# A change to a kernel

A Trainium2 kernel in raw Bass. Each change is traced through the code before it is run; then its result is given, and at the end why.

## The inputs

The reference program's inputs, by name, type and shape:

~~~text
L0_attn_x: float32 [4, 1024, 512]
L0_attn_norm1_w: float32 [512]
L0_attn_wq: float32 [512, 256]
L0_attn_wk: float32 [512, 256]
L0_attn_wv: float32 [512, 512]
L0_attn_w_ig: float32 [512, 8]
L0_attn_b_ig: float32 [8]
L0_attn_w_fg: float32 [512, 8]
L0_attn_b_fg: float32 [8]
L0_attn_w_og: float32 [512, 512]
L0_attn_mh_w: float32 [512]
L0_attn_w_out: float32 [512, 512]
L0_attn_norm2_w: float32 [512]
L0_attn_w_gate: float32 [512, 2048]
L0_attn_w_up: float32 [512, 2048]
L0_attn_w_down: float32 [2048, 512]
L0_ffn_lut: float32 [16]
L0_ffn_gate_idx: int32 [1376, 512]
L0_ffn_up_idx: int32 [1376, 512]
L0_ffn_down_idx: int32 [512, 1376]
~~~

## The kernel

This version passes the check below. Parts that the changes do not touch are left out, as marked.

~~~python
import concourse.bass as bass
from concourse import mybir
from contextlib import ExitStack
import numpy as np
P = 128
D = 512
KT = D // P
H = 8
DQ = 32
DV = 64
VS = DV + 1
G = 2
HG = H // G
BATCH, SEQ = 4, 1024
TOK = 512
NB = TOK // P
HALVES = SEQ // TOK
# ... lines 18 to 20 left out
NM = FF // P
# ... lines 22 to 39 left out
def plan(kind):
    first, end = span_of(kind)
# ... lines 42 to 79 left out
    def __init__(self, sem, per_pass, names, credit=0, ahead=0):
        self.sem, self.per_pass, self.names, self.credit, self.ahead = sem, per_pass, names, credit, ahead
# ... lines 82 to 84 left out
        b, half = at
# ... lines 86 to 93 left out
    def __init__(self, sem, per_pass, names, early, credit=0):
# ... lines 95 to 103 left out
class Tiles:
    def __init__(self, sems, per_pass, done):
        self.gate = Steps(sems["pe_gate"], per_pass, ["done"], credit=done)
        self.up = Steps(sems["pe_up"], per_pass, ["done"], credit=2 + done)
        self.down = Steps(sems["pe_down"], per_pass, ["done"], credit=2 + done)
        self.tanh = Steps(sems["act_tanh"], per_pass, ["done"], credit=done)
        self.hid = Steps(sems["act_hid"], per_pass, ["hi"], credit=done)
        self.gated = Steps(sems["vec_gate"], per_pass, ["done"], credit=1 + done)
        self.hm = Steps(sems["vec_hm"], per_pass, ["done"], credit=1 + done)
        self.low = Steps(sems["pool_hid"], per_pass, ["lo"], credit=1 + done)
def program(nc, x, w_attn, w_gates, norm1, b_gates, mh_w, norm2, w_mlp, lut, idx, out):
# ... lines 115 to 117 left out
    with ctx:
        def sb(name, shape, dt=f32):
            return ctx.enter_context(nc.sbuf_tensor(name, shape, dt))
        def sem(name):
            return ctx.enter_context(nc.semaphore(name))
        mlp_parts = nc.dram_tensor("mlp_parts", (NM, P, 6 * D), f32, kind="Internal").ap()
        ghost_parts = nc.dram_tensor("ghost_parts", (NFP, P, 6 * D), f32, kind="Internal").ap()
# ... lines 125 to 127 left out
        mlp_rows = nc.dram_tensor("mlp_rows", (BATCH * SEQ, D), f32, kind="Internal").ap()
        WQ = [sb(f"qk_w_{s}", [P, KT, D], f32r) for s in ("hi", "lo")]
        with nc.sbuf_tensor("look_w", [P, 16, D], f32) as look_w:
# ... lines 131 to 133 left out
        WVO = [sb(f"vo_w_{s}", [P, 2, KT, D], f32r) for s in ("hi", "lo")]
        WO = [sb(f"out_w_{s}", [P, KT, D], f32r) for s in ("hi", "lo")]
# ... lines 136 to 140 left out
        W3 = sb("gud", [P, 2, 3, 2, D], f32r)
        XN = [sb(f"xn_{i}", [P, NB, D]) for i in range(2)]
        XH = [[sb(f"act{i}_{s}", [P, KT, TOK], f32r) for s in ("hi", "lo")] for i in range(2)]
        th = sb("th", [P, TOK])
        hm = sb("hm", [P, TOK])
        HH = [sb(f"hidden_{s}", [P, TOK], f32r) for s in ("hi", "lo")]
# ... lines 147 to 170 left out
        mv = sb("mv", [P, NB, 2])
        ve = sb("ve", [P, NB])
        rs = sb("rs", [P, NB])
# ... lines 174 to 211 left out
        ACC = [ctx.enter_context(nc.psum_tensor(f"acc{i}", [P, D], f32)) for i in range(NB)]
        GB = ctx.enter_context(nc.psum_tensor("gate_bank", [P, TOK], f32))
        UB = ctx.enter_context(nc.psum_tensor("up_bank", [P, TOK], f32))
        A = ctx.enter_context(nc.psum_tensor("bank_a", [P, TOK], f32))
        B = ctx.enter_context(nc.psum_tensor("bank_b", [P, TOK], f32))
        AB = [B, A]
# ... lines 218 to 222 left out
        mlp_lo = [sem(f"mlp_lo_{s}") for s in ("gu", "dn")]
        st_gu = [sem(f"st_gu{i}") for i in range(2)]
        st_dn = [sem(f"st_dn{i}") for i in range(2)]
        vec_copy = sem("vec_copy")
        ld_xt = [sem(f"ld_xt{i}") for i in range(2)]
        st_xt = sem("st_xt")
# ... lines 229 to 234 stand in the diff
        ld_wv = [sem(f"ld_wv{i}") for i in range(2)]
        ld_vo = [sem(f"ld_vo{i}") for i in range(2)]
        st_vo = sem("st_vo")
        ld_idx = [sem(f"ld_idx{i}") for i in range(2)]
# ... lines 239 to 243 left out
        st_x1 = sem("st_x1")
        st_mlp = [sem(f"st_mlp{i}") for i in range(2)]
# ... lines 246 to 254 left out
        sp_passed = sem("sp_passed")
# ... lines 256 to 272 left out
        act_hoT = Steps(sem("act_hoT"), NB, ["hi"])
        act_h2T = Steps(sem("act_h2T"), NB, ["hi"])
        act_xT = Steps(sem("act_xT"), NB, ["hi"], ahead=NB)
# ... lines 276 to 279 left out
        vec_unit = FirstAhead(sem("vec_unit"), UNITS, ["masked", "weights", "before", "heads", "update", "state"], 1)
        vec_norm = Steps(sem("vec_norm"), NB, ["size", "floor", "inverse", "divided", "squares", "sums", "mean", "scaled", "gated"])
        vec_hoT = Steps(sem("vec_hoT"), NB, ["lo"])
        vec_x1 = Steps(sem("vec_x1"), NB, ["x1", "stats", "mv", "ms", "ms2"])
# ... lines 284 to 291 stand in the diff
        pool_mx = Steps(sem("pool_mx"), NB, ["done"], credit=1)
        act_qbd = Steps(sem("act_qbd"), UNITS, ["h0", "h1", "h2", "h3"])
        pool_vw = Steps(sem("pool_vw"), UNITS, ["done"])
        pool_norm = Steps(sem("pool_norm"), NB, ["root"])
        pool_x1 = Steps(sem("pool_x1"), NB, ["root"])
        pool_ln = Steps(sem("pool_ln"), 1, ["root", "root1"], ahead=1)
        vec_rest = Steps(sem("vec_rest"), 2 * NB, ["done"], credit=1 - BATCH * HALVES * 2 * NB)
# ... lines 299 to 308 left out
        MLP = Tiles(tile_sems, NM, 0)
        GHO = Tiles(tile_sems, NF, BATCH * HALVES * (NM - NF))
        POOL_CONSTS = 14
        IDENT_DONE = 3
        FIRST, SECOND, TAIL = (0, 0), (0, 1), (BATCH, 0)
        def here(at, place):
            return isinstance(at[0], int) and at == place
        def previous(at):
            return at[0], at[1] - 1
        def looks(at):
            return here(at, TAIL) or not isinstance(at[0], int)
# ... lines 320 to 334 left out
        pair = look_w[:, 4:6, :]
# ... lines 336 to 362 left out
        def xt_bank(at, i):
            return AB[i % 2] if here(at, PRE) else ACC[2 + i % 2] if here(at, FIRST) else (B, A, GB, UB)[i]
        def ho_bank(at, i):
            return A if not here(at, FIRST) else GB if i < NB - 1 else ACC[3]
        def raw_w(kind, k):
            return XN[1][:, k, :] if kind == 1 else raw_gu[:, k // 2, (k % 2) * D:(k % 2 + 1) * D]
        def w_part(s, kind):
            return WQ[s] if kind == 0 else WVO[s][:, kind - 1, :, :] if kind < 3 else WO[s]
        def loads(of, at, t):
            b, half = at
            if of is MLP:
                return b * (NM * 16) + ((half * NM + t) // 2 + 1) * 16
            done = BATCH * HALVES * (NM - NF) // 2
            return b * (NF * 16) + (done + (half * NF + t) // 2 + 1) * 16
        def slot(of, at, t):
            return (at[1] * (NM if of is MLP else NF) + t) % 2
        PRE = (0, -1)
        def tiles_left(e, steps, at):
            if not here(at, FIRST):
                e.wait_ge(steps.sem, steps.before(previous(at)))
        def wait(e, steps, at, k, name="done"):
            e.wait_ge(steps.sem, steps.of(at, k, name))
# ... lines 385 to 390 stand in the diff
                sp.sem_inc(ld_dn[z], 16 * NM // 2)
            for dst, src in ((n1[:], norm1), (lt[:], lut), (n2[:], norm2), (gb[:], b_gates), (mhb[:], mh_w)):
                sp.dma_start(dst, src).then_inc(ld_const, 16)
            sp.dma_start(raw_dn[:, 0:KT * 2 * H], w_gates).then_inc(ld_wg, 16)
            def load_w(kind):
                for z in range(2):
                    dst = XN[1][:, 2 * z:2 * z + 2, :].rearrange("p k n -> p (k n)") if kind == 1 else raw_gu[:, z, :]
# ... lines 398 to 402 left out
            def reload_vo(kind):
                for s in range(2):
                    sp.dma_start(w_part(s, kind).rearrange("p k n -> p (k n)").bitcast(f32), vo_parts[kind - 1, s])\
                        .then_inc(ld_vo[kind - 1], 16)
# ... lines 407 to 409 left out
            def store_gu(m):
                z = m % 2
                sp.wait_ge(mlp_lo[0], m + 1)
                sp.dma_start(mlp_parts[m, :, 0:4 * D], W3[:, z, 0:2, :, :].rearrange("p g z n -> p (g z n)").bitcast(f32))\
                    .then_inc(st_gu[z], 16)
            def store_dn(m):
                z = m % 2
                sp.wait_ge(mlp_lo[1], m + 1)
                sp.dma_start(mlp_parts[m, :, 4 * D:6 * D], W3[:, z, 2, :, :].rearrange("p z n -> p (z n)").bitcast(f32))\
                    .then_inc(st_dn[z], 16)
            def load_gu(of, at, t):
                z = slot(of, at, t)
                sp.wait_ge(of.up.sem, of.up.of(at, t, "done") - 2)
                src = (mlp_parts if of is MLP else ghost_parts)[t, :, 0:4 * D]
                sp.dma_start(W3[:, z, 0:2, :, :].rearrange("p g z n -> p (g z n)").bitcast(f32), src).then_inc(ld_gu[z], 16)
            def load_dn(of, at, t):
                z = slot(of, at, t)
                sp.wait_ge(of.down.sem, of.down.of(at, t, "done") - 2)
                src = (mlp_parts if of is MLP else ghost_parts)[t, :, 4 * D:6 * D]
                sp.dma_start(W3[:, z, 2, :, :].rearrange("p z n -> p (z n)").bitcast(f32), src).then_inc(ld_dn[z], 16)
            def rows_of(array, first):
                rows = array[first:first + TOK, :] if isinstance(first, int) else array[bass.ds(first, TOK), :]
                return rows.rearrange("(i p) n -> p i n", p=P)
            def load_next(at):
                b, half = at
                nxt = ((b * HALVES + half + 1) % (BATCH * HALVES)) * TOK
                sp.dma_start(XN[1 - half][:], rows_of(x, nxt)).then_inc(ld_x[1 - half], 16)
            def store_chunk(at, n):
                sp.wait_ge(ghost_lo, count(at, PER_PAIR, n + 1))
                sp.sem_inc(sp_passed, 1)
                sp.dma_start(part_of(ghost_parts, at, n, 2 * D), pair.rearrange("p z n -> p (z n)")).then_inc(st_w, 16)
            def store_xt(n, parts):
                for s in range(2):
                    src = parts[s][:, :, :].rearrange("p k n -> p (k n)").bitcast(f32)
                    if isinstance(n, int):
                        dst = xt_parts[n, s]
                    else:
                        dst = xt_parts[bass.ds(n, 1), s].rearrange("a p n -> (a p) n")
                    sp.dma_start(dst, src).then_inc(st_xt, 16)
            def load_xt(n, s):
                dst = XH[n % 2][s][:, :, :].rearrange("p k n -> p (k n)").bitcast(f32)
# ... lines 451 to 460 left out
            wait(sp, vec_ln, FIRST, 0, f"xn{NB - 1}")
            load_mlp(0)
            wait(sp, vec_xT, FIRST, NB - 1, "lo")
            store_xt(1, XH[1])
            wait(sp, vec_x1, FIRST, NB - 1, "x1")
            sp.dma_start(rows_of(x1_rows, 0), XN[0][:]).then_inc(st_x1, 16)
            sp.wait_ge(mlp_lo[1], 1)
            load_mlp(1)
            sp.wait_ge(st_vo, 64)
            wait(sp, pe_o, SECOND, NB - 1)
            for m in (2, 3, 4):
                load_mlp(m)
            def tiles(at):
                b, half = at
# ... lines 475 to 484 stand in the diff
                        if t:
                            store_dn(t - 1)
                        if 2 <= t and t + 3 < NM:
                            load_mlp(t + 3)
                    elif t + 1 < NM:
                        load_gu(MLP, mb, t + 1)
                    elif here(at, TAIL):
                        sp.wait_ge(st_w, (BATCH - 1) * 16 * PER_PAIR)
                        load_gu(GHO, at, 0)
                    else:
# ... lines 495 to 500 stand in the diff
                            reload_vo(1)
                        upto = uppers_by(kind, t) if t == NM - 1 else uppers_by(kind, t - 1) if t else 0
                        while stored < upto:
                            store_chunk(at, stored)
                            stored += 1
                        if t == NM - 1 and kind < 2:
                            pair_stored(sp, at, stored - 1)
                            sp.sem_inc(sp_passed, 1)
                            reload_vo(2)
                    if here(at, TAIL):
                        continue
                    if t == 8:
                        wait(sp, vec_norm, at, NB - 1, "gated")
                        sp.sem_inc(sp_passed, 1)
                        load_next(at)
                    if t == 11:
                        wait(sp, vec_x1, at, NB - 1, "x1")
                        sp.sem_inc(sp_passed, 1)
                        sp.dma_start(rows_of(x1_rows, (b * HALVES + half) * TOK), XN[half][:]).then_inc(st_x1, 16)
                if here(at, TAIL):
                    return
                if here(at, SECOND):
                    store_dn(NM - 1)
                    reload_vo(1)
                    reload_vo(2)
                    for z in range(2):
# ... lines 527 to 549 stand in the diff
                for t in range(NF):
                    if t + 1 < NF:
                        load_gu(GHO, at, t + 1)
                    elif n + 1 < len(blocks):
                        load_gu(GHO, blocks[n + 1], 0)
# ... lines 555 to 557 left out
                    if t in (1, 2) and n + 1 < len(blocks):
                        if t == 1 and n:
                            wait(sp, GHO.up, blocks[n - 1], NF - 1)
                        elif t == 1:
                            wait(sp, MLP.up, (BATCH, -1), NM - 1)
                        load_xt(n + 1, t - 1)
                    if t == 3:
                        if n:
                            wait(sp, vec_out, blocks[n - 1], NB - 1)
                            sp.dma_start(rows_of(out, (n - 1) * TOK), rest[1 - half]).then_inc(st_out[1 - half], 16)
                        else:
                            wait(sp, vec_out, (BATCH, -1), NB - 1)
                            sp.dma_start(rows_of(mlp_rows, (BATCH * HALVES - 1) * TOK), XN[0][:]).then_inc(st_mlp[0], 16)
                    if t == 4:
                        sp.wait_ge(st_out[half], 16 * (n // 2 + 1))
                        sp.dma_start(rest[half], rows_of(x, n * TOK)).then_inc(ld_rest[0], 16)
                    if t == 5:
                        sp.wait_ge(vec_rest.sem, vec_rest.before(at))
                        sp.dma_start(rest[2], rows_of(x1_rows, n * TOK)).then_inc(ld_rest[1], 16)
                    if t == 6:
                        if n == 0:
                            for z in range(2):
                                sp.wait_ge(st_mlp[z], 16 * BATCH)
                        sp.dma_start(rest[3], rows_of(mlp_rows, n * TOK)).then_inc(ld_rest[2], 16)
            last = blocks[-1]
            for i in range(NB):
                first = (BATCH * HALVES - 1) * TOK + i * P
                wait(sp, vec_out, last, i)
                sp.dma_start(out[first:first + P, :], rest[last[1]][:, i, :]).then_inc(st_out[last[1]], 16)
# ... lines 587 to 589 left out
        def _(pe):
            pe.sem_inc(pe_unit.sem, 1)
            pe.sem_inc(MLP.up.sem, 2)
            pe.sem_inc(MLP.down.sem, 2)
            def split(dst, lhs, rhs, first=True, last=True):
                for k, (l, r) in enumerate(zip(lhs, rhs)):
                    for n, (a, c) in enumerate(((0, 0), (0, 1), (1, 0))):
                        mm = pe.matmul(dst, l[a], r[c], start=first and k == 0 and n == 0,
                                       stop=last and k == len(lhs) - 1 and n == 2)
                return mm
            def pair(t, *ix):
                return (t[0][ix], t[1][ix])
            S_ = slice(None)
            def toks(i):
                return slice(i * P, (i + 1) * P)
            def proj(at, n):
                kind, i = n // NB, n % NB
                if i == 0:
                    if here(at, FIRST):
                        pe.wait_ge(vec_w, (kind + 2) * KT)
                    elif kind and looks(at):
                        pe.wait_ge(ld_vo[kind - 1], at[0] * 64 + (32 * at[1] - 32))
                if n < 2:
                    wait(pe, vec_xT, previous(at), NB - 2 + n, "lo")
# ... lines 614 to 622 left out
            def transposes(dst, srcs, stage):
                for k, s in enumerate(srcs):
                    mm = pe.transpose(dst[:, k * P:(k + 1) * P], s, ident[:])
                mm.then_inc(stage.sem, 1)
            def q_k_T(at, i):
# ... lines 628 to 630 left out
                else:
                    tiles_left(pe, MLP.gated, at)
                    if here(at, SECOND):
                        wait(pe, vec_hoT, FIRST, NB - 2, "lo")
                transposes(GB, [qn[:, i % 2, g * P:(g + 1) * P] for g in range(G)]
                           + [kn[:, i, g * P:(g + 1) * P] for g in range(G)], pe_qkT)
            def unit_1(at, u):
# ... lines 638 to 646 left out
                elif u >= 4 and u % 2 == 1 or u == 3:
                    wait(pe, vec_hoT, at, u // 2 - 1, "lo")
# ... lines 649 to 661 left out
            def unit_2(at, u):
# ... lines 663 to 667 left out
                for h in range(HG):
                    c = (j * H + g * HG + h) * VS
                    mm = pe.matmul(pick(at, u, A, ACC[0])[:, h * P:h * P + VS], pick(at, u, ct, ct2)[:, h, :], va[:, c:c + VS], start=True, stop=True)
                mm.then_inc(pe_unit.sem, 1)
# ... lines 672 to 677 left out
            def ho_T(at, i):
# ... lines 679 to 681 left out
                elif i and i < NB - 1:
                    wait(pe, vec_hoT, at, i - 1, "lo")
                f = hn[:, :, :].rearrange("p h d -> p (h d)")
                transposes(ho_bank(at, i), [f[:, k * P:(k + 1) * P] for k in range(KT)], pe_hoT)
            def out_proj(at, i):
                wait(pe, vec_hoT, at, NB - 1, "lo")
# ... lines 688 to 695 left out
                split((ACC[i] if here(at, FIRST) else AB[i % 2])[:], [pair(XH[at[1]], S_, k, toks(i)) for k in range(KT)],
                      [pair(WO, S_, k, S_) for k in range(KT)]).then_inc(pe_out.sem, 1)
# ... lines 698 to 707 left out
            def x_T(at, i, src):
                wait(pe, vec_ln, at, 0, f"xn{i}")
                if here(at, PRE) or here(at, FIRST):
                    if i >= 2:
                        wait(pe, vec_xT, at, i - 2, "lo")
                elif i < 2:
                    wait(pe, vec_h2S, at, i + 2, "scaled")
                else:
                    wait(pe, MLP.gated if i == 2 else MLP.hm, previous(at), NM - 1)
                transposes(xt_bank(at, i), [src[:, i, k * P:(k + 1) * P] for k in range(KT)], pe_xT)
            def gate(of, at, t, act, stage=None):
                z = slot(of, at, t)
                if of is MLP and here(at, FIRST):
                    pe.wait_ge(mlp_lo[0], t + 1)
                else:
                    pe.wait_ge(ld_gu[z], loads(of, at, t))
# ... lines 724 to 727 left out
                if t == 0:
                    if of is MLP:
                        wait(pe, vec_h2T, at, NB - 1, "lo")
                        if not stage:
                            wait(pe, vec_xT, at, NB - 1, "lo")
                    elif here(at, TAIL):
                        wait(pe, vec_xT, previous(at), NB - 1, "lo")
                    else:
                        n = (at[0] - BATCH) * HALVES + at[1]
                        pe.wait_ge(ld_xt[n % 2], 32 * ((n + 1) // 2))
                    pe.sem_inc(pe_passed, 1)
                split(GB[:], [(W3[:, z, 0, 0, toks(k)], W3[:, z, 0, 1, toks(k)]) for k in range(KT)],
                      [pair(act, S_, k, S_) for k in range(KT)]).then_inc(of.gate.sem, 1)
            def up(of, at, t, act, stage=None):
# ... lines 742 to 746 left out
                split(UB[:], [(W3[:, z, 1, 0, toks(k)], W3[:, z, 1, 1, toks(k)]) for k in range(KT)],
                      [pair(act, S_, k, S_) for k in range(KT)]).then_inc(of.up.sem, 1)
            def down(of, at, t, last):
                z = slot(of, at, t)
                if t == 0:
                    pe.wait_ge(vec_out.sem, vec_out.before(at))
                    if here(at, FIRST):
                        wait(pe, vec_h2S, at, NB - 1, "scaled")
                if of is MLP and here(at, FIRST):
# ... lines 756 to 764 stand in the diff
                    pe.wait_ge(vec_w, KT)
                wait(pe, vec_xT, previous(at), NB - 1, "lo")
                tiles_left(pe, MLP.hm, at)
                for k in range(KT):
                    pe.matmul(UB[0:4 * H, :], WG[:, k, :, :], XH[at[1]][0][:, k, :], start=k == 0, stop=False)
                    mm = pe.matmul(UB[0:2 * H, :], WG[:, k, 0, :], XH[at[1]][1][:, k, :], start=False, stop=k == KT - 1)
                mm.then_inc(pe_gates.sem, 1)
                if not isinstance(at[0], int):
                    down(MLP, previous(previous(at)), NM - 1, NM - 1)
                proj(at, 0)
                wait(pe, act_gates, at, 0, "logits")
                pe.sem_inc(pe_passed, 1)
                for i in range(NB):
                    mm = pe.transpose(UB[:, i * 4 * H:(i + 1) * 4 * H], gts[:, toks(i)], ident[0:4 * H, 0:4 * H])
                mm.then_inc(pe_gates.sem, 1)
                proj(at, 1)
                if here(at, SECOND):
# ... lines 782 to 784 left out
                if here(at, SECOND):
# ... lines 786 to 790 left out
                pe.sem_inc(pe_passed, 1)
                for i in range(NB):
                    mm = pe.transpose(UB[0:40, toks(i)], gt[:, i, :], ident[:])
                mm.then_inc(pe_gates.sem, 1)
# ... lines 795 to 797 left out
                for n in range(5, 9):
                    proj(at, n)
                    if n == 6 and here(at, SECOND):
# ... lines 801 to 804 left out
                pe.sem_inc(pe_passed, 1)
                for i in range(NB):
                    pe.transpose(UB[:, i * RW:(i + 1) * RW], rwe[0:RW, toks(i)], ident[0:RW, 0:RW])
                for g in range(G):
                    c = NB * RW + g * NB
                    mm = pe.matmul(UB[:, c:c + NB], rep[:, g * HG:(g + 1) * HG, :], rwe[0:H, P - 1::P],
                                   start=True, stop=True)
                mm.then_inc(pe_gates.sem, 1)
                for n in range(9, 12):
                    proj(at, n)
            def tiles(at):
                mb = previous(at)
                act = XH[mb[1] % 2]
                stage = None if here(at, TAIL) else at
                fill = {}
                if stage:
# ... lines 821 to 828 left out
                    fill[9, 0] = [(out_proj, 1)]
                    fill[9, 1] = [(out_proj, 2)]
                    fill[9, 2] = [(out_proj, 3)]
                    fill[10, 0] = [(h2_T, 0), (h2_T, 1)]
# ... lines 833 to 838 stand in the diff
                    for f, a in fill.get((t, 1), []):
                        f(at, a)
                    if stage and t == NM - 1:
                        for i in range(NB):
                            x_T(at, i, XN[1 - at[1]])
                    if t:
                        down(MLP, mb, t - 1, NM - 1)
# ... lines 846 to 848 left out
            for i in range(NB):
                x_T(PRE, i, XN[0])
# ... lines 851 to 861 left out
                        x_T(FIRST, 2 * (u - 4) + i, xn_first)
            front(SECOND)
            tiles(SECOND)
            with pe.Fori(1, BATCH) as b:
# ... lines 866 to 872 stand in the diff
                at = (BATCH + n // HALVES, n % HALVES)
                for t in range(NF):
                    gate(GHO, at, t, XH[at[1]])
                    up(GHO, at, t, XH[at[1]])
                    of, place, k = behind
                    down(of, place, k, NM - 1 if of is MLP else NF - 1)
                    behind = (GHO, at, t)
            down(GHO, at, NF - 1, NF - 1)
        @block.scalar
        def _(act):
            def x_T(at, i):
                wait(act, pe_xT, at, i)
                if not here(at, PRE) and not here(at, FIRST):
                    wait(act, MLP.up, previous(at), NM - 1)
                act.activation(XH[1 - at[1] % 2][0][:, :, i * P:(i + 1) * P], xt_bank(at, i)[:].rearrange("p (k n) -> p k n", k=KT),
# ... lines 888 to 894 left out
            def hid(of, at, t):
                wait(act, of.hm, at, t)
                act.wait_ge(of.down.sem, of.down.of(at, t, "done") - 1)
                act.activation(HH[0][:], hm[:], ACT.Copy).then_inc(of.hid.sem, 1)
# ... lines 899 to 916 left out
            def mlp_hi_(m, part):
                z = m % 2
                act.wait_ge(ld_mlp[raw_slot(m)], raw_loads(m))
                if m >= 2:
                    act.wait_ge((st_gu, st_dn)[part][z], 16 * (m // 2))
                    wait(act, (MLP.up, MLP.down)[part], FIRST, m - 2)
                kinds = slice(2, 3) if part else slice(0, 2)
                act.activation(W3[:, z, kinds, 0, :], raw_part(m)[:, kinds, :], ACT.Copy).then_inc(mlp_hi[part], 1)
# ... lines 925 to 934 left out
            def look_step(at, n, what):
                first, end = span_of(look_kind(at))
# ... lines 937 to 957 left out
                else:
                    if what == 3:
                        act.wait_ge(look_b0, count(at, PER_PAIR, n + 1))
                    if what == 2 and n >= first + 2:
# ... lines 962 to 965 left out
                if what == "z" and n + 1 < (LEFT if here(at, TAIL) else PER_PAIR):
                    if n:
                        act.wait_ge(look_act, in_act(at, n - 1, "m3"))
                        act.wait_ge(look_b0, count(at, PER_PAIR, n))
                        act.sem_inc(act_passed, 1)
                    load_idx(at, n + 1)
            def upper(at, n):
                act.wait_ge(look_vec, in_vec(at, n, STEPS_V))
# ... lines 974 to 980 stand in the diff
                x_T(PRE, i)
            weights_hi(1)
            act.wait_ge(vec_const, 7)
            def front(at):
# ... lines 985 to 987 left out
                first = here(at, FIRST)
                def split(m):
                    if here(at, SECOND):
                        for part in (0, 1):
                            mlp_hi_(m, part)
                def h2_T(i):
                    wait(act, vec_h2S, FIRST, i, "scaled")
                    act.activation(XH[0][0][:, :, i * P:(i + 1) * P], ct[:, :, :] if i % 2 else qbd[:, :, :],
# ... lines 996 to 1056 left out
                elif here(at, SECOND):
                    act.wait_ge(st_x1, 16)
                    wait(act, vec_h2, FIRST, NB - 1)
                else:
                    act.wait_ge(st_mlp[1 - half], b * 16)
# ... lines 1062 to 1082 left out
            def qbd_(at, u):
# ... lines 1084 to 1089 left out
                else:
                    wait(act, vec_h2T, previous(at), NB - 1, "lo")
# ... lines 1092 to 1104 left out
            def units_first():
                qbd_(FIRST, 0)
                qbd_(FIRST, 1)
                for u in range(UNITS):
# ... lines 1109 to 1111 left out
                    if u == 0:
                        act.wait_ge(pool_w, 2)
                        act.dma_start(x_raw, x[TOK:2 * TOK, :].rearrange("(i p) n -> p i n", p=P)).then_inc(ld_x[1], 16)
# ... lines 1115 to 1120 left out
            def tiles(at):
                mb = previous(at)
# ... lines 1123 to 1130 left out
                for t in range(NM):
# ... lines 1132 to 1145 left out
                    if looks(at) and not stage:
                        if t == 0:
                            for z in range(2):
                                act.wait_ge(ld_vo[z], 32 + 32 * HALVES * (BATCH - 1))
# ... lines 1150 to 1163 left out
                hid(MLP, mb, NM - 1)
            front(FIRST)
            units_first()
            front(SECOND)
            tiles(SECOND)
            with act.Fori(1, BATCH) as b:
                for half in range(HALVES):
# ... lines 1171 to 1174 left out
            load_idx(TAIL, 0)
            tiles(TAIL)
            for n in range(BATCH * HALVES):
                at = (BATCH + n // HALVES, n % HALVES)
                for t in range(NF):
                    tanh(GHO, at, t)
                    hid(GHO, at, t)
        @block.vector
        def _(dve):
# ... lines 1184 to 1191 stand in the diff
                for i in range(NB):
                    dve.bn_aggr(mv[:, i, :], st6[:, i, :]).then_inc(vec_ln.sem, 1)
                wait(dve, vec_ln, at, 0, f"mv{NB - 1}")
                dve.tensor_scalar(ve[:], mv[:, :, 1], EPS_LN, None, ALU.add).then_inc(vec_ln.sem, 1)
            def ln_square(at):
                wait(dve, pool_ln, at, 0, "root")
                dve.tensor_tensor(ve[:], rs[:], rs[:], ALU.mult).then_inc(vec_ln.sem, 1)
                wait(dve, vec_ln, at, 0, "r2")
                dve.tensor_tensor(ve[:], ve[:], mv[:, :, 1], ALU.mult).then_inc(vec_ln.sem, 1)
                wait(dve, vec_ln, at, 0, "vr")
# ... lines 1202 to 1220 stand in the diff
            ln_stats(PRE, XN[0], 0, 16)
# ... lines 1222 to 1228 stand in the diff
                dve.tensor_tensor(XH[1 - at[1] % 2][1][:, :, i * P:(i + 1) * P], xt_bank(at, i)[:].rearrange("p (k n) -> p k n", k=KT),
# ... lines 1230 to 1235 stand in the diff
                nonlocal n
                n += 1
                ins.then_inc(vec_const, 1)
            const(dve.tensor_reduce(bdm[:], ident[:].rearrange("p (h d) -> p h d", h=HG), AX.X, ALU.add))
# ... lines 1240 to 1243 left out
            const(dve.tensor_scalar(mhb[:], mhb[:], 0.5, None, ALU.mult))
            const(dve.tensor_tensor(ld[:], lt[:, 1::2], lt[:, 0::2], ALU.subtract))
            weights_lo(1)
# ... lines 1247 to 1260 left out
            def choose(at, n, q):
# ... lines 1262 to 1266 left out
                dve.sem_inc(vec_passed, 1)
                dve.copy_predicated(level_of(n, lower), mask_of(n, k).bitcast(i32), level_of(n, upper)).then_inc(look_vec, 1)
            def gated(of, at, t):
                wait(dve, of.tanh, at, t)
                dve.scalar_tensor_tensor(th[:], th[:], 1.0, GB[:], ALU.add, ALU.mult).then_inc(of.gated.sem, 1)
            def product(of, at, t):
                wait(dve, of.up, at, t)
                wait(dve, of.gated, at, t)
                dve.wait_ge(of.low.sem, of.low.of(at, t, "lo") - 1)
                dve.scalar_tensor_tensor(hm[:], th[:], 0.5, UB[:], ALU.mult, ALU.mult).then_inc(of.hm.sem, 1)
            def x1_(at, i):
# ... lines 1278 to 1283 left out
                wait(dve, vec_x1, at, i, "stats")
                dve.sem_inc(vec_passed, 1)
                dve.bn_aggr(mv[:, i, :], st6[:, i, :]).then_inc(vec_x1.sem, 1)
                wait(dve, vec_x1, at, i, "mv")
                dve.scalar_tensor_tensor(ve[:, i:i + 1], mv[:, i, 0:1], mv[:, i, 0:1], mv[:, i, 1:2],
                                         ALU.mult, ALU.add).then_inc(vec_x1.sem, 1)
                wait(dve, vec_x1, at, i, "ms")
                dve.tensor_scalar(ve[:, i:i + 1], ve[:, i:i + 1], EPS_RMS, None, ALU.add).then_inc(vec_x1.sem, 1)
            def h2_(at, i):
# ... lines 1293 to 1295 left out
                dve.tensor_scalar((h2_rows0 if here(at, FIRST) else h2_rows)[i], XN[at[1]][:, i, :], rs[:, i:i + 1], None,
                                  ALU.mult).then_inc(vec_h2.sem, 1)
            def h2_scale(at, i):
                wait(dve, pe_h2T, at, i)
                if i >= 2:
                    wait(dve, act_h2T, at, i - 2, "hi")
                    wait(dve, vec_h2T, at, i - 2, "lo")
                dst = ct if i % 2 else qbd
                src = ACC[i] if here(at, FIRST) else AB[i % 2]
                dve.tensor_tensor(dst[:, :, :], src[:].rearrange("p (k n) -> p k n", k=KT),
                                  n2[:].unsqueeze(2).to_broadcast([P, KT, P]), ALU.mult).then_inc(vec_h2S.sem, 1)
            def h2_lo(at, i):
                dst = ct if i % 2 else qbd
                wait(dve, act_h2T, at, i, "hi")
# ... lines 1310 to 1312 left out
            def front(at):
                b, half = at
                first = here(at, FIRST)
# ... lines 1316 to 1343 left out
                if here(at, SECOND):
# ... lines 1345 to 1349 left out
                    dve.wait_ge(st_x1, 16)
                elif not first:
                    dve.wait_ge(st_mlp[1 - half], b * 16)
# ... lines 1353 to 1436 left out
            def unit_3(at, u):
# ... lines 1438 to 1445 left out
                dve.scalar_tensor_tensor(kv[:, g, :, :], kv[:, g, :, :], rn[:, c:c + 1], tt[:, :, :],
                                         ALU.mult, ALU.add).then_inc(vec_unit.sem, 1)
            def norm_1(at, j):
                c = j * RW + 64
                squares = sq2 if here(at, FIRST) and j == NB - 1 else sq
                wait(dve, vec_unit, at, 2 * j + 1, "heads")
                dve.scalar_tensor_tensor(nm[:], hr[:, :, DV], -1.0, hr[:, :, DV], ALU.mult, ALU.max)\
                    .then_inc(vec_norm.sem, 1)
                wait(dve, vec_norm, at, j, "size")
                dve.tensor_tensor(nm[:], nm[:], rn[:, c:c + H], ALU.max).then_inc(vec_norm.sem, 1)
                wait(dve, vec_norm, at, j, "floor")
                dve.reciprocal(sm[:], nm[:]).then_inc(vec_norm.sem, 1)
                wait(dve, vec_norm, at, j, "inverse")
                if j:
                    wait(dve, pe_hoT, at, j - 1)
                dve.tensor_tensor(hn[:, :, :], hr[:, :, 0:DV], sm[:].unsqueeze(2).to_broadcast([P, H, DV]),
                                  ALU.mult).then_inc(vec_norm.sem, 1)
                wait(dve, vec_norm, at, j, "divided")
                wait(dve, act_unit, at, min(2 * j + 2, UNITS - 1) if here(at, FIRST) else 2 * j + 1, "exp")
                dve.tensor_tensor(squares[:, :, :], hn[:, :, :], hn[:, :, :], ALU.mult).then_inc(vec_norm.sem, 1)
                wait(dve, vec_norm, at, j, "squares")
                dve.tensor_reduce(nm[:], squares[:, :, :], AX.X, ALU.add).then_inc(vec_norm.sem, 1)
                wait(dve, vec_norm, at, j, "sums")
                dve.tensor_scalar(sm[:], nm[:], 1 / DV, EPS_RMS, ALU.mult, ALU.add).then_inc(vec_norm.sem, 1)
            def norm_2(at, j):
                wait(dve, pool_norm, at, j, "root")
                dve.tensor_tensor(hn[:, :, :], hn[:, :, :], rh[:].unsqueeze(2).to_broadcast([P, H, DV]),
                                  ALU.mult).then_inc(vec_norm.sem, 1)
                wait(dve, vec_norm, at, j, "scaled")
                wait(dve, vec_o, at, NB - 1)
                dve.tensor_tensor(hn[:, :, :], hn[:, :, :], og(at[1])[:, j, :].rearrange("p (h d) -> p h d", h=H),
                                  ALU.mult).then_inc(vec_norm.sem, 1)
            def ho_T(at, j):
                wait(dve, act_hoT, at, j, "hi")
# ... lines 1480 to 1486 left out
            def units_first():
# ... lines 1488 to 1515 left out
                for i in range(NB):
                    dve.tensor_copy(XN[1][:, i, :], xn_first[:, i, :]).then_inc(vec_copy, 1)
            def tiles(at):
                b, half = at
                mb = previous(at)
# ... lines 1521 to 1523 left out
                for t in range(NM):
# ... lines 1525 to 1533 left out
                    gated(MLP, mb, t)
# ... lines 1535 to 1546 left out
                    product(MLP, mb, t)
                    if not stage and t == 0:
                        for z in range(2):
                            dve.wait_ge(ld_vo[z], 32 + 32 * HALVES * (BATCH - 1))
# ... lines 1551 to 1553 left out
                        h2_scale(at, 3)
                        h2_lo(at, 2)
                        h2_lo(at, 3)
                    if stage and t < UNITS:
# ... lines 1558 to 1567 stand in the diff
                    if stage and t == 8:
                        ho_T(at, NB - 1)
                    if stage and t == 9:
                        h2_(at, 0)
# ... lines 1572 to 1576 left out
                    if stage:
                        if t == 11:
                            ln_stats(at, XN[1 - half], 1 - half, b * 16 + (16 + 16 * half))
                        if t == 12:
                            ln_square(at)
                        if t == 13:
                            ln_apply(at, XN[1 - half], 1 - half)
# ... lines 1584 to 1587 left out
                wait(dve, MLP.down, mb, NM - 1)
                dve.wait_ge(st_x1, b * (16 * HALVES) + (16 * half + 16))
                for i in range(NB):
                    dve.tensor_copy(XN[half][:, i, :], ACC[i][:]).then_inc(vec_out.sem, 1)
            def add_ghosts(at):
                half = at[1] % 2
                wait(dve, GHO.down, at, NF - 1)
                wait(dve, vec_rest, at, 2 * NB - 1)
                for i in range(NB):
                    dve.tensor_tensor(rest[half][:, i, :], rest[half][:, i, :], ACC[i][:], ALU.add).then_inc(vec_out.sem, 1)
# ... lines 1598 to 1608 left out
            for n in range(BATCH * HALVES):
                at = (BATCH + n // HALVES, n % HALVES)
                half = at[1]
                for t in range(NF):
                    gated(GHO, at, t)
                    product(GHO, at, t)
                    if t == 0 and n == 0:
                        wait(dve, MLP.down, (BATCH, -1), NM - 1)
                        for i in range(NB):
                            dve.tensor_copy(XN[0][:, i, :], ACC[i][:]).then_inc(vec_out.sem, 1)
# ... lines 1619 to 1631 left out
        def _(pool):
# ... lines 1633 to 1652 left out
            def root(dst, src, n, stage):
                pool.tensor_tensor(dst, src, half_pow[:, 0:n], ALU.pow).then_inc(stage.sem, 1)
            def ln_root(at):
                wait(pool, vec_ln, at, 0, "ve")
                root(rs[:], ve[:], NB, pool_ln)
            def ln_root1(at, par):
                wait(pool, vec_ln, at, 0, "ve1")
# ... lines 1660 to 1666 left out
            pool.sem_inc(pool_mx.sem, 1)
            pool.sem_inc(MLP.low.sem, 1)
            def out_weights_lo():
                for z in range(2):
                    pool.wait_ge(act_w, 4 * KT + 2 * z + 2)
                    pool.tensor_tensor(WO[1][:, 2 * z:2 * z + 2, :].rearrange("p k n -> p (k n)"), raw_gu[:, z, :],
                                       WO[0][:, 2 * z:2 * z + 2, :].rearrange("p k n -> p (k n)").bitcast(f32),
                                       ALU.subtract).then_inc(pool_w, 1)
            def mlp_lo_(m, part):
                z = m % 2
                pool.wait_ge(mlp_hi[part], m + 1)
                for g in (2,) if part else (0, 1):
                    ins = pool.tensor_tensor(W3[:, z, g, 1, :], raw_part(m)[:, g, :], W3[:, z, g, 0, :].bitcast(f32),
                                             ALU.subtract)
                ins.then_inc(mlp_lo[part], 1)
# ... lines 1682 to 1688 left out
            def hid(of, at, t):
                wait(pool, of.hid, at, t, "hi")
                pool.tensor_tensor(HH[1][:], hm[:], HH[0][:].bitcast(f32), ALU.subtract).then_inc(of.low.sem, 1)
# ... lines 1692 to 1733 left out
            def tiles(at):
                mb = previous(at)
                half = at[1]
                stage = None if here(at, TAIL) else at
                done = 0
                if here(at, SECOND):
                    for m in (0, 1):
                        for part in (0, 1):
                            mlp_lo_(m, part)
                if stage:
                    mx_(at, 0)
                for t in range(NM):
                    if stage and t in (2, 4, 6, 8):
                        norm_root(at, t // 2 - 1)
                    if t:
                        hid(MLP, mb, t - 1)
                    if stage:
                        if t < UNITS:
                            vw_(at, t)
                        if here(at, SECOND) and 1 <= t < NM - 1:
# ... lines 1754 to 1766 stand in the diff
                            lower(at, n)
                            done += 1
                    if stage:
                        if t == 12:
# ... lines 1771 to 1773 left out
                hid(MLP, mb, NM - 1)
            units_first()
            tiles(SECOND)
            with pool.Fori(1, BATCH) as b:
                for half in range(HALVES):
# ... lines 1779 to 1781 left out
            tiles(TAIL)
            for n in range(BATCH * HALVES):
                for t in range(NF):
                    hid(GHO, (BATCH + n // HALVES, n % HALVES), t)
# ... lines 1786 to 1826 left out
~~~

## The check

Each version is built for the chip and then run in the instruction-level simulator with its race detector on. The run must end, and the outputs must be finite and agree with the reference within bounds. A version can fail by a data race, a semaphore race, a deadlock, NaN or inf, wrong values, a read of memory that it has not written, or a refusal by the build. The simulator fills memory that was never written with NaN and refuses most reads of bytes that still belong to an earlier tile.

## Change 1, to the kernel above

~~~diff
--- before.py
+++ after.py
@@ -229,6 +229,7 @@
         ghost_hi = sem("ghost_hi")
         ghost_lo = sem("ghost_lo")
         ld_x = [sem(f"ld_x{i}") for i in range(2)]
+        ld_first = [sem(f"ld_first{i}") for i in range(NB)]
         ld_rest = [sem(f"ld_rest{i}") for i in range(3)]
         ld_wg = sem("ld_wg")
         ld_wr = [sem(f"ld_wr{i}") for i in range(2)]
@@ -284,8 +285,8 @@
         vec_h2 = Steps(sem("vec_h2"), NB, ["done"])
         vec_h2S = Steps(sem("vec_h2S"), NB, ["scaled"])
         vec_h2T = Steps(sem("vec_h2T"), NB, ["lo"], credit=1)
-        LN = [f"stats{i}" for i in range(NB)] + [f"mv{i}" for i in range(NB)] + ["ve", "r2", "vr", "ve1", "r1q", "r1h"] \
-            + [f"xn{i}" for i in range(NB)]
+        LN = [f"stats{i}" for i in range(NB)] + [f"mv{i}" for i in range(NB)] + ["ve", "r2", "vr", "ve1"] \
+            + [f"xn{i}" for i in range(NB)] + ["r1q", "r1h"]
         vec_ln = Steps(sem("vec_ln"), 1, LN, ahead=1)
         vec_xT = Steps(sem("vec_xT"), NB, ["lo"], ahead=NB)
         vec_out = Steps(sem("vec_out"), NB, ["done"], credit=1)
@@ -385,6 +386,7 @@
         block = ctx.enter_context(nc.Block())
         @block.sync
         def _(sp):
+            sp.sem_inc(ld_x[0], 16)
             for z in range(2):
                 sp.sem_inc(st_out[z], 16)
                 sp.sem_inc(ld_gu[z], 16 * NM // 2)
@@ -475,10 +477,6 @@
                 mb = previous(at)
                 kind = look_kind(at)
                 stored = span_of(kind)[0]
-                if not here(at, TAIL) and not here(at, SECOND):
-                    wait(sp, vec_xT, mb, NB - 1, "lo")
-                    sp.sem_inc(sp_passed, 1)
-                    store_xt(b * HALVES + half, XH[half])
                 for t in range(NM):
                     if here(at, SECOND):
                         store_gu(t)
@@ -495,6 +493,15 @@
                         load_gu(MLP, at, 0)
                     if not here(at, SECOND):
                         load_dn(MLP, mb, t)
+                    if t == 0 and not here(at, SECOND):
+                        wait(sp, vec_out, previous(mb), NB - 1)
+                        sp.sem_inc(sp_passed, 1)
+                        first = (b * HALVES + half) * TOK + -2 * TOK
+                        sp.dma_start(rows_of(mlp_rows, first), XN[1 - half][:]).then_inc(st_mlp[1 - half], 16)
+                        if not here(at, TAIL):
+                            wait(sp, vec_xT, mb, NB - 1, "lo")
+                            sp.sem_inc(sp_passed, 1)
+                            store_xt(b * HALVES + half, XH[half])
                     if looks(at):
                         if t == NM - 1 and kind < 2:
                             sp.wait_ge(look_vec, in_vec(at, span_of(kind)[1] - 1, STEPS_V))
@@ -527,23 +534,19 @@
                         sp.wait_ge(st_gu[z], 16 * NM // 2)
                         sp.wait_ge(st_dn[z], 16 * NM // 2)
                     load_gu(MLP, at, 0)
-                wait(sp, vec_out, mb, NB - 1)
-                sp.sem_inc(sp_passed, 1)
-                first = (b * HALVES + half) * TOK + -TOK
-                sp.dma_start(rows_of(mlp_rows, first), XN[half][:]).then_inc(st_mlp[half], 16)
             tiles(SECOND)
             with sp.Fori(1, BATCH) as b:
                 for half in range(HALVES):
                     tiles((b, half))
-            for z in range(2):
-                sp.wait_ge(ld_vo[z], 32 + 32 * HALVES * (BATCH - 1))
-            sp.wait_ge(st_xt, 32 * (BATCH * HALVES - 1))
-            sp.wait_ge(st_x1, 16 * BATCH * HALVES)
             tiles(TAIL)
             sp.wait_ge(st_w, 16 * ((BATCH - 1) * PER_PAIR + LEFT))
             sp.wait_ge(pool_pad, 1)
             pad = INTER - (NF - 1) * P
             sp.dma_start(ghost_parts[NF - 1, pad:P, 4 * D:6 * D], va[pad:P, 0:2 * D]).then_inc(st_pad, 16)
+            for z in range(2):
+                sp.wait_ge(ld_vo[z], 32 + 32 * HALVES * (BATCH - 1))
+            sp.wait_ge(st_xt, 32 * (BATCH * HALVES - 1))
+            sp.wait_ge(st_x1, 16 * BATCH * HALVES)
             blocks = [(BATCH + n // HALVES, n % HALVES) for n in range(BATCH * HALVES)]
             for n, at in enumerate(blocks):
                 half = at[1]
@@ -756,9 +759,13 @@
                     pe.wait_ge(mlp_lo[1], t + 1)
                 else:
                     pe.wait_ge(ld_dn[z], loads(of, at, t))
+                wait(pe, of.hid, at, t, "hi")
+                for i in range(NB):
+                    for n in range(2):
+                        pe.matmul(ACC[i][:], HH[0][:, toks(i)], W3[:, z, 2, n, :], start=t == 0 and n == 0, stop=False)
                 wait(pe, of.low, at, t, "lo")
                 for i in range(NB):
-                    mm = split(ACC[i][:], [pair(HH, S_, toks(i))], [(W3[:, z, 2, 0, :], W3[:, z, 2, 1, :])], first=t == 0, last=t == last)
+                    mm = pe.matmul(ACC[i][:], HH[1][:, toks(i)], W3[:, z, 2, 0, :], start=False, stop=t == last)
                 mm.then_inc(of.down.sem, 1)
             def front(at):
                 if here(at, FIRST):
@@ -833,6 +840,8 @@
                     fill[10, 1] = [(h2_T, 2), (h2_T, 3)]
                 for t in range(NM):
                     gate(MLP, mb, t, act, stage)
+                    if t == 0 and not stage:
+                        down(MLP, previous(mb), NM - 1, NM - 1)
                     for f, a in fill.get((t, 0), []):
                         f(at, a)
                     up(MLP, mb, t, act, stage)
@@ -866,7 +875,6 @@
                 for half in range(HALVES):
                     front((b, half))
                     tiles((b, half))
-            down(MLP, (BATCH, -2), NM - 1, NM - 1)
             tiles(TAIL)
             behind = (MLP, (BATCH, -1), NM - 1)
             for n in range(BATCH * HALVES):
@@ -974,7 +982,8 @@
                 if n > span_of(look_kind(at))[0]:
                     pair_stored(act, at, n - 1)
                 act.activation(pair[:, 0, :].bitcast(f32r), level_of(n, 2), ACT.Copy).then_inc(ghost_hi, 1)
-            act.dma_start(XN[0][:], x[0:TOK, :].rearrange("(i p) n -> p i n", p=P)).then_inc(ld_x[0], 16)
+            for i in range(NB):
+                act.dma_start(XN[0][:, i, :], x[i * P:(i + 1) * P, :]).then_inc(ld_first[i], 16)
             gates_hi()
             weights_hi(0)
             for i in range(NB):
@@ -1184,8 +1193,11 @@
             for steps in (vec_out, vec_h2T, vec_rest, MLP.hm, MLP.gated):
                 dve.sem_inc(steps.sem, 1)
             def ln_stats(at, xs, par, loads):
-                dve.wait_ge(ld_x[par], loads)
+                if not here(at, PRE):
+                    dve.wait_ge(ld_x[par], loads)
                 for i in range(NB):
+                    if here(at, PRE):
+                        dve.wait_ge(ld_first[i], 16)
                     dve.bn_stats(st6[:, i, :], xs[:, i, :]).then_inc(vec_ln.sem, 1)
                 wait(dve, vec_ln, at, 0, f"stats{NB - 1}")
                 dve.sem_inc(vec_passed, 1)
@@ -1202,19 +1214,19 @@
                 dve.tensor_scalar(ve[:], ve[:], EPS_RMS, None, ALU.add).then_inc(vec_ln.sem, 1)
             def ln_apply(at, xs, par, src=None):
                 src = xs if src is None else src
+                for i in range(NB):
+                    dve.tensor_scalar(xs[:, i, :], src[:, i, :], mv[:, i, 0:1], rs[:, i:i + 1], ALU.subtract, ALU.mult)\
+                        .then_inc(vec_ln.sem, 1)
                 wait(dve, pool_ln, at, 0, "root1")
                 dve.tensor_scalar(r1[par][:, 1, :], r1[par][:, 0, :], QSCALE, None, ALU.mult).then_inc(vec_ln.sem, 1)
                 dve.tensor_scalar(r1[par][:, 2, :], r1[par][:, 0, :], 0.5, None, ALU.mult).then_inc(vec_ln.sem, 1)
-                for i in range(NB):
-                    dve.tensor_scalar(xs[:, i, :], src[:, i, :], mv[:, i, 0:1], rs[:, i:i + 1], ALU.subtract, ALU.mult)\
-                        .then_inc(vec_ln.sem, 1)
             def gates_lo():
                 for k in range(KT):
                     dve.wait_ge(act_w, k + 1)
                     dve.scalar_tensor_tensor(WG[:, k, 1, :], raw_dn[:, k * 2 * H:(k + 1) * 2 * H], n1[:, k:k + 1],
                                              WG[:, k, 0, :].bitcast(f32), ALU.mult, ALU.subtract).then_inc(vec_w, 1)
-            def weights_lo(kind):
-                for k in range(KT):
+            def weights_lo(kind, ks=range(KT)):
+                for k in ks:
                     dve.wait_ge(act_w, (kind + 1) * KT + k + 1)
                     dve.scalar_tensor_tensor(w_part(1, kind)[:, k, :], raw_w(kind, k), n1[:, k:k + 1],
                                              w_part(0, kind)[:, k, :].bitcast(f32), ALU.mult, ALU.subtract).then_inc(vec_w, 1)
@@ -1222,7 +1234,6 @@
             dve.wait_ge(ld_const, 16 * 5)
             gates_lo()
             ln_square(PRE)
-            weights_lo(0)
             ln_apply(PRE, XN[0], 0)
             def x_T(at, i):
                 wait(dve, act_xT, at, i, "hi")
@@ -1230,6 +1241,7 @@
                                   XH[1 - at[1] % 2][0][:, :, i * P:(i + 1) * P].bitcast(f32), ALU.subtract).then_inc(vec_xT.sem, 1)
             for i in range(NB):
                 x_T(PRE, i)
+                weights_lo(0, [i])
             dve.wait_ge(pool_const, POOL_CONSTS)
             n = 0
             def const(ins):
@@ -1558,10 +1570,10 @@
                         if t in (2, 4, 6):
                             norm_2(at, t // 2 - 1)
                         unit_2(at, t)
+                        if t % 2:
+                            norm_1(at, t // 2)
                         if looks(at):
                             look_up(at, steps_taken(half, t))
-                        if t % 2:
-                            norm_1(at, t // 2)
                         unit_3(at, t)
                         if t in (2, 4, 6):
                             ho_T(at, t // 2 - 1)
@@ -1754,13 +1766,13 @@
                             mlp_lo_(t + 1, 0)
                         if t in (1, 3, 5):
                             mx_(at, t // 2 + 1)
-                        if here(at, SECOND) and t >= 2:
-                            mlp_lo_(t, 1)
                         if t in (9, 10):
                             x1_root(at, 0 if t == 9 else 3)
                         if t == 9:
                             x1_root(at, 1)
                             x1_root(at, 2)
+                        if here(at, SECOND) and t >= 2:
+                            mlp_lo_(t, 1)
                     if looks(at):
                         kind = look_kind(at)
                         for n in range(span_of(kind)[0] + done, uppers_by(kind, t)):
~~~

### Trace

1. Hunks, in order.
- New semaphores `ld_first[0..3]`.
- `LN` puts `r1q`, `r1h` after `xn0..3`.
- SP pre-credits `ld_x[0]` by 16.
- `store_xt` moves from the head of SP `tiles` into its t == 0 pass.
- The store of an XN buffer to `mlp_rows` moves from the end of `tiles(at)` to t == 0 of the next `tiles`, with buffer `XN[1 - half]` and offset `-2 * TOK`.
- SP's waits on `ld_vo`, `st_xt`, `st_x1` move behind `tiles(TAIL)` and the pad store.
- PE `down` becomes a hi part after `of.hid` and a lo part after `of.low`, into ACC[0..3].
- The `down` of (BATCH, -2), tile NM-1, moves behind gate 0 of TAIL.
- ACT loads XN[0] in four DMAs; DVE waits for each.
- `ln_apply` writes xn before r1; `weights_lo(0)` is interleaved with `x_T(PRE, i)`.
- `norm_1` precedes `look_up`; pool `mlp_lo_(t, 1)` follows `x1_root`.

2. First load. `act.dma_start(XN[0][:, i, :], x[i * P:(i + 1) * P, :])` has [128, 512] on both sides and matches the old "(i p) n" layout. `dve.wait_ge(ld_first[i], 16)` stands before each `bn_stats` of block i, each DMA has its own semaphore, and 16 is the full count, which the Trainium skill's page on DMA requires. Does `ld_x[0]` still count? SECOND waits on par 0 for 0 + 16 + 16 = 32: the SP credit 16 plus `load_next(SECOND)` 16. For (1, 1) it is 48, one more load. No partial sum meets either wait.

3. `ln_apply`. xn reads `mv` and `rs`. `mv3` was waited in `ln_stats`; `rs` comes from pool `root`, and `ln_square` waits on `"root"` before it. `root1` is needed only by r1, whose wait is still directly in front. The names follow the issue order: ve, r2, vr, ve1, four xn, then r1q, r1h. Who reads r1, and by which wait? Those lines are left out. A wait by name on r1h follows the list; a wait on xn3 alone would no longer cover r1. The consumers plausibly sit behind projections, and `proj` and the gates wait for `vec_xT ... "lo"`, whose DVE instructions are issued after r1h. The printed lines show no reader that breaks; this stays a residual risk.

4. PRE order. DVE now runs x_T(0), weights_lo k=0, x_T(1), k=1 and so on. `vec_w` still counts 4 gates, then k = 0..3 of kind 0. ACT issues `weights_hi(0)` before its `x_T(PRE, i)`, so act_w ≥ 5..8 is met without x_T. PE's x_T(2) waits for vec_xT 0, given before k=0. No cycle.

5. Late `mlp_rows` store. For (1, 0): half 0, buffer XN[1], first = 2·512 − 1024 = 0, wait vec_out of previous(mb) = (1, -2), which is FIRST. DVE wrote FIRST's output into `XN[half]` with SECOND's half, 1. Match. For (1, 1): XN[0], first = 512. For TAIL: XN[1], first = 6·512, vec_out (4, -2). Row 7 is still stored by block 0 at t == 3 from XN[0]. Totals: st_mlp[1] is (1,0), (2,0), (3,0), TAIL = 64; st_mlp[0] is three plus the block store = 64, equal to `16 * BATCH`.

6. Can front(at) hang on this? ACT and DVE wait there for `st_mlp[1 - half]` ≥ 16b; at (1, 0) that is st_mlp[1] ≥ 16, now supplied by SP in tiles((1, 0)), t == 0. Before it SP does `load_gu(MLP, mb, 1)`, whose wait "- 2" needs up of the preceding block's last tile, and `load_dn(MLP, mb, 0)`, needing down of its tile NM-2. Both are finished by PE in the preceding `tiles`. Then vec_out needs the last down, which PE `front` issues after only `vec_xT` and `MLP.hm` waits. The DVE copies cannot sit behind the front wait, since the old store also needed them first. The chain closes. `load_next` at t == 8 overwrites XN[1-half] after `vec_norm` gated, downstream of that front wait.

7. `store_xt`. It still waits `vec_xT, mb` and stores XH[half] with n = 2b + half. Does it come too late for writers of XH[half]? Everything ahead of it on SP is available by step 6, and the waits of these writers are unchanged. Seven stores give 224, the value still waited before the ghost blocks, the first printed users that load XH again. In TAIL, ACT and DVE have their own `ld_vo` waits at t == 0; the chunks SP reads from `pair` come through `ghost_lo`. The `st_x1` wait before the DVE copies is its own.

8. `down`. HH[0] is complete at `of.hid`; ACT rewrites HH only after `down - 1`, and the increment is on the last matmul, in PE program order. Each ACC[i] is a whole bank; `start` occurs once, for t == 0, n == 0, so its bits are cleared once and the later five products of t = 0 and 1 add. That is the PSUM page's rule: one `first_mm`, then none. W3 slot z is waited for before both parts. The lo weight times the lo hidden is omitted as before; three products remain.

9. TAIL order on PE: gate 0 of (4, -1), down (4, -2) NM-1, up 0, then t = 1 with down 0. Gate needs `ld_gu`, loaded at t == NM-1 of (3, 1), and, without stage, vec_xT of (4, -1). Can DVE be stuck in the copies before that x_T? The `front` wait for vec_xT precedes its `down` in every earlier round, so x_T precedes the copies. The same wait frees GB. down 0 waits for vec_out.before at t = 1, after the moved down. SP's t == 0 store then finds vec_out (4, -2). No cycle.

10. `norm_1` before `look_up`. At odd t it waits for heads (given by `unit_2` just before), pe_hoT j-1, and exp of unit 2j+1. At t = 3, j = 1: `ho_T(at, 0)` on DVE at t = 2 already waited for act_hoT 0, later than pe_hoT 0. Exp of unit t feeds that unit's weights and heads by the stage names, though the exact lines are left out. `norm_1` uses nm, sm, hn, sq; the printed look-up lines use other tensors.

11. Pool, SECOND. At t = 9 x1_root 0..2 now precede mlp_lo_(9, 1). PE reaches out_proj 2 at fill (9, 1), before down(8), and down(9) is in PE's t = 10. At t = 10 x1_root 3 needs out_proj 3 after down(8), served by mlp_lo_(8, 1); even if it needs down(9), mlp_lo_(9, 1) is done by then. `mlp_lo_(t + 1, 0)` stays ahead, so up(10) is fed. SP's store_dn(9) only waits longer. No hang appears.

12. Weighing. No printed line shows a fault. The riskiest new access is the delayed DMA read of XN[1-half], closed by `dve.wait_ge(st_mlp[1 - half], b * 16)` in front together with the vec_out wait on SP. The remaining doubt is readers of r1 and XH in omitted lines. The forecast is a pass.

Verdict before the run: it passes the check (chance of passing: 77 in 100).

### Result

The version failed with a data race.

~~~text
RaceCondition: Single-core race (core 0)
READ(gud) without proper synchronization with prior op WRITE(gud) which is Pool instruction #130, but this READ is only synchronized with Pool instructions through #129.
Prior Instruction I-16726 :  PL TensorTensor wait:S[mlp_hi_dn]>=16 out=[dt.float32r@gud_set+5632:[[6144, 128], [1, 512]]] in=[dt.float32@raw_mlp_set+5632:[[6144, 128], [1, 512]], dt.float32@gud_set+5120:[[6144, 128], [1, 512]]] op=AluOpType.subtract  update:S[mlp_lo_dn]++1
Current Instruction I-2811 :  PE Matmult out=[dt.float32@acc0_set:[[512, 128], [1, 512]]] in=[dt.float32r@gud_set+5632:[[6144, 128], [1, 512]], dt.float32r@hidden_hi_set:[[512, 128], [1, 128]]] start_tensor_calc=False stop_tensor_calc=False tile_size=(128, 128) tile_position=(0, 0) 
~~~

## Trying a fix

PE's read of `gud` at element 5632 (3072 + 2048 + 512) is `W3[:, 1, 2, 1, :]`. Pool wrote it in `mlp_lo_(15, 1)`, waiting for `mlp_hi_dn` >= 16. The reader is likely the last FIRST `down`, issued in `front((b, 0))` as (b, -2). Its symbolic place misses `here(at, FIRST)`, so it waits for `ld_dn[1]` >= 256 - 128 = 128 at b = 1, exactly SP's credit. Formerly `of.low` covered the weights too, because Pool's `hid` 15 follows `mlp_lo_(15, 1)`. The split puts the hi product, which reads both weight parts, behind `of.hid` only; that reaches Pool's tile 14. PE needs all NM `mlp_lo[1]` increments before this `down`. The other MLP downs of FIRST take the `mlp_lo` branch; later blocks and ghosts read loaded weights, so one wait here suffices.

~~~diff
--- before.py
+++ after.py
@@ -778,4 +778,5 @@
                 mm.then_inc(pe_gates.sem, 1)
                 if not isinstance(at[0], int):
+                    pe.wait_ge(mlp_lo[1], NM)
                     down(MLP, previous(previous(at)), NM - 1, NM - 1)
                 proj(at, 0)
~~~

Pool increments `mlp_lo[1]` once per tile, so NM is its final count and includes tile 15; that write in turn follows ACT's hi part. The same `down` already waited for Pool's later `hid` 15, so the new wait adds no dependency that could close a cycle, and later rounds find it met. The early `of.hid` product stays. What remains is a second fault behind this one, above all readers of `r1` or `XH` in left-out lines. Chance of passing: 80 in 100.

The patched version passed the check.

The pass confirms that one PE wait for the low down weights removes the reported race, and that no second fault stops this check; it was not run on a chip. It is a cure. Tile 15's first hi product, which reads no low weights, waits too on the loop's first trip, so that overlap is narrowed; the others keep theirs. Slot 0 needs no such wait. The other hunks passed only together.

## Why change 1 failed

An engine's program order helps another engine only through a semaphore raised after the needed write; the Trainium skill's overview also says that engines synchronise only through semaphores. Before the change every matmul of `down` stood behind `wait(pe, of.low, at, t, "lo")`, and that Pool increment came after Pool's weight write. An increment by ACT carries no such order for the tile in question. A chip may therefore read stale weights; not run.

The trace in hindsight. Step 8 went wrong: "W3 slot z is waited for before both parts." It assumed that whichever branch ran, its wait covered the low half of W3. Step 6 had even noted the last `down` inside PE `front` and its few waits, but did not take that call through `down`.

Working `loads(MLP, (b, -2), 15)` at b = 1 and setting it beside the initial credit would have shown an empty wait. The moved `wait(pe, of.low, at, t, "lo")` would then have stood out as the only order against the Pool write, with two of the three products of each bank now in front of it.

Step 11 checked `mlp_lo_(9, 1)` and `mlp_lo_(8, 1)` for hangs but never the final m = 15. Step 12's "No printed line shows a fault" was therefore false. It named the delayed `mlp_rows` store as the riskiest access; the moved low-weight read was riskier, and the patched version passes with that store left as it was.

To carry over. When an instruction is moved ahead of a semaphore wait, check every operand that the wait also ordered by its engine's program order, at each call site. Compute the remaining load wait against its initial credit, above all where a loop's first trip passes a symbolic place that a first-case test cannot match.
